# A change to a kernel

A Trainium2 kernel in raw Bass. Each change is traced through the code before it is run; then its result is given, and at the end why.

## The inputs

From the reference program:

~~~python
kernel_name = 'mk_rec_standalone_d1_rec_r8_88d6e7'
~~~

The reference program's inputs, by name, type and shape:

~~~text
r_visual: float32 [2048, 256]
r_user_id: int32 [2048]
r_hour: int32 [2048]
r_scale: float32 [2048, 1]
r_gender: int32 [2048]
r_age: int32 [2048]
r_attribute: int32 [2048]
L0_rec_user_emb: float32 [125000, 64]
L0_rec_hour_emb: float32 [24, 64]
L0_rec_gender_emb: float32 [2, 64]
L0_rec_age_emb: float32 [8, 64]
L0_rec_attr_emb: float32 [40, 64]
L0_rec_visu_w: float32 [64, 256]
L0_rec_visu_b: float32 [64]
L0_rec_fm_w: float32 [2, 125074]
L0_rec_fm_b: float32 [2]
L0_rec_w1: float32 [512, 384]
L0_rec_b1: float32 [512]
L0_rec_w2: float32 [512, 512]
L0_rec_b2: float32 [512]
L0_rec_w3: float32 [2, 512]
L0_rec_b3: float32 [2]
~~~

## The kernel

This version passes the check below. Parts that the changes do not touch are left out, as marked.

~~~python
import concourse.bass as bass
from concourse import mybir
from contextlib import ExitStack
P = 128
ROWS = 2048
GROUP = 256
TILES_PER_GROUP = GROUP // P
GROUPS = ROWS // GROUP
TILES = ROWS // P
EMB = 64
VIS = 256
HIDDEN = 512
HALF = HIDDEN // 2
KT = HIDDEN // P
FIELD_SIZES = (24, 2, 8, 40)
LOOKUP = sum(FIELD_SIZES)
BIAS_ROWS = 2
ROWS_A = LOOKUP + BIAS_ROWS
ROWS_B = LOOKUP - FIELD_SIZES[0]
USERS = 125000
VOCAB = USERS + LOOKUP
TAB_COLS = 2 * EMB + 4
SMALL = 4
REST_COLS = EMB + SMALL
FM_COLS = TAB_COLS + REST_COLS
ALONE = TILES - 2
FOLD_COLS = 2 * P
EARLY_COLS = FOLD_COLS + 3
VISW_COLS = 2 * EMB + 1
ADDED_TILES = 2
def rec_program(nc, visual, user_ids, lookup_inputs, scale_cols, user_emb, fm_user, hidden1_w, fold_w,
# ... lines 32 to 36 left out
    ALU = mybir.AluOpType
    ACT = mybir.ActivationFunctionType
    ctx = ExitStack()
    with ctx:
        def sb(name, shape, dt=fp32):
            return ctx.enter_context(nc.sbuf_tensor(name, shape, dt))
        def pb(name, shape, dt=fp32):
            return ctx.enter_context(nc.psum_tensor(name, shape, dt))
        def sem(name):
            return ctx.enter_context(nc.semaphore(name))
        def r(ap):
            return ap.bitcast(fp32r)
# ... lines 49 to 59 left out
        visb = visw_in[:, 2 * EMB:VISW_COLS]
        ident = sb("ident", [P, P])
# ... lines 62 to 85 left out
        user_rows = sb("user_rows", [P, TILES, EMB])
# ... lines 87 to 94 left out
        xa_hi = sb("xa_hi", [P, 2, GROUP])
        xa_lo = sb("xa_lo", [P, 2, GROUP])
# ... lines 97 to 127 left out
        ps_xa = pb("ps_xa", [P, 512])
        ps_h = [pb(f"ps_h{j}", [P, 2, GROUP]) for j in range(2)]
        ps_fm = pb("ps_fm", [P, 512])
        ps_l2 = [pb(f"ps_l2_{j}", [P, HIDDEN]) for j in range(4)]
        ids_in = sem("ids_in")
        early_in = sem("early_in")
        fold_in = sem("fold_in")
        bias_in = sem("bias_in")
        visw_in_done = sem("visw_in_done")
        ident_in = sem("ident_in")
        tab_in = sem("tab_in")
        lookups_in = [sem(f"lookups_in{g}") for g in range(GROUPS)]
        visual_in = [sem(f"visual_in{g}") for g in range(GROUPS)]
        w1_in = sem("w1_in")
        w2_in = [sem(f"w2_in{k}") for k in range(KT)]
        out_rows_in = sem("out_rows_in")
        scale_c_in = sem("scale_c_in")
        user_in = [sem(f"user_in{g}") for g in range(GROUPS)]
        fm_rows_in = sem("fm_rows_in")
        out_done = sem("out_done")
        dve_step = sem("dve_step")
        act_step = sem("act_step")
        emb_idx_ready = sem("emb_idx_ready")
        fm_idx_ready = sem("fm_idx_ready")
        tables_tanh = sem("tables_tanh")
        fold_done = sem("fold_done")
        fold_hi_done = sem("fold_hi_done")
        fold_lo_done = sem("fold_lo_done")
        w1_hi_done = sem("w1_hi_done")
        w1_lo_done = sem("w1_lo_done")
        w2_hi_done = [sem(f"w2_hi_done{k}") for k in range(KT)]
        w2_lo_done = [sem(f"w2_lo_done{k}") for k in range(KT)]
        tab_signed = sem("tab_signed")
        tab_done = sem("tab_done")
# ... lines 162 to 173 left out
        vis_lo_done = sem("vis_lo_done")
        vis_ready = sem("vis_ready")
        vis_rest_done = sem("vis_rest_done")
        vis_summed = sem("vis_summed")
        xa_ready = sem("xa_ready")
        xa_hi_done = sem("xa_hi_done")
        xa_lo_done = sem("xa_lo_done")
        h_ready = sem("h_ready")
        first_ready = sem("first_ready")
# ... lines 183 to 206 left out
        def tiles(g):
            return slice(g * TILES_PER_GROUP, (g + 1) * TILES_PER_GROUP)
        def codes(g):
            return lookup_in[:, g, 0, :]
        def scales(g):
            return lookup_in[:, g, 1, :].bitcast(fp32)
        def fold_bank(half):
            return (ps_fm, ps_l2[2])[half][:, 0:HALF]
        def xa_bank(g):
            return ps_fm if g == 1 else ps_xa
        def inputs_of(g):
            return xa_bank(g)[:, GROUP:2 * GROUP]
        def first_bank(m):
            return ps_h[m][:, 0, :] if m < 2 else ps_l2[3][:, (m - 2) * GROUP:(m - 1) * GROUP]
        def first_part(n):
            return (ps_h[n][:, 0, :], slice(n, n + 1)) if n < 2 else (ps_l2[3][:], slice(2, 4))
        def last_half(half):
            return ps_l2[(3, 0)[half]][:, half * HALF:(half + 1) * HALF]
        block = ctx.enter_context(nc.Block())
        @block.sync
        def _(sp):
            def group_in(g):
                sp.dma_start(vis_in[:, g], visual[:, g]).then_inc(visual_in[g], 16)
                sp.dma_start(lookup_in[:, g], lookup_inputs[:, g]).then_inc(lookups_in[g], 16)
            def w2_chunk(k):
                sp.dma_start(w2_raw[:, k, :], w2[:, k, :]).then_inc(w2_in[k], 16)
            sp.dma_start(ids[:], user_ids).then_inc(ids_in, 16)
            sp.dma_start(early[:], early_in_dram).then_inc(early_in, 16)
            sp.dma_start(fold_w_sb[:], fold_w).then_inc(fold_in, 16)
            sp.dma_start(visw_in[:], visu_w).then_inc(visw_in_done, 16)
            group_in(0)
            sp.dma_start(w1_raw[:], hidden1_w).then_inc(w1_in, 16)
            sp.dma_start(ident[:], identity).then_inc(ident_in, 16)
            sp.dma_start(vis_in[:, 1], visual[:, 1]).then_inc(visual_in[1], 16)
            w2_chunk(0)
            w2_chunk(1)
            w2_chunk(2)
            w2_chunk(3)
            sp.dma_start(lookup_in[:, 1], lookup_inputs[:, 1]).then_inc(lookups_in[1], 16)
            sp.dma_start(tab[:], lookup_tables).then_inc(tab_in, 16)
            sp.dma_start(scale_c[:], scale_cols).then_inc(scale_c_in, 16)
            sp.dma_start(out_b[:], out_rows.rearrange("(a j) n -> a j n", a=1)
                         .to_broadcast([P, 3, HIDDEN])).then_inc(out_rows_in, 16)
            for g in range(2, GROUPS):
                group_in(g)
            sp.wait_ge(probs_done, 3)
            sp.dma_start(out, probs[:]).then_inc(out_done, 16)
            sp.wait_ge(out_done, 16)
        @block.gpsimd
        def _(pool):
            def gather_users(lo, hi):
                for t in range(lo, hi):
                    nc.gpsimd.indirect_dma_start(
                        out=user_rows[:, t, :], out_offset=None, in_=user_emb,
                        in_offset=bass.IndirectOffsetOnAxis(ap=emb_idx[:, t:t + 1], axis=0),
                    ).then_inc(user_in[t // TILES_PER_GROUP], 16)
            nc.gpsimd.memset(fold_bias[:], 0.0).then_inc(bias_zeroed, 1)
            pool.wait_ge(emb_idx_ready, 1)
            gather_users(0, 4)
            pool.wait_ge(w2_in[KT - 1], 16)
            gather_users(4, TILES)
            pool.wait_ge(fm_idx_ready, 1)
            for t in range(TILES):
                nc.gpsimd.indirect_dma_start(
                    out=fm_rows[:, t, :], out_offset=None, in_=fm_user,
                    in_offset=bass.IndirectOffsetOnAxis(ap=fm_idx[:, t:t + 1], axis=0),
                ).then_inc(fm_rows_in, 16)
            for g in range(GROUPS):
                pool.wait_ge(user_in[g], 16 * TILES_PER_GROUP)
                pool.wait_ge(fm_face_done, g + 1)
                nc.gpsimd.tensor_tensor(out=fm_rest[:, tiles(g), :], in0=fm_small[:, tiles(g), SMALL:SMALL + EMB],
                                        in1=user_rows[:, tiles(g), :], op=ALU.add).then_inc(users_added, 1)
                pool.wait_ge(users_added, g + 1)
                pool.wait_ge(fm_taken, g + 1)
                nc.gpsimd.tensor_tensor(out=fm_total[:, tiles(g), :], in0=fm_sum[:, tiles(g), :],
                                        in1=fm_rest[:, tiles(g), :], op=ALU.add).then_inc(totals_ready, 1)
            both = lambda x: x.rearrange("p (t a) -> p t a", a=1).to_broadcast([P, ALONE, 2])
            pool.wait_ge(dots_done, ALONE)
            pool.wait_ge(base_done, 1)
            nc.gpsimd.tensor_tensor(out=logits[:], in0=mlp[:, 0:ALONE, :], in1=base[:, 0:ALONE, :],
                                    op=ALU.add).then_inc(early_logits, 1)
            pool.wait_ge(early_top, 1)
            nc.gpsimd.tensor_tensor(out=shifted[:], in0=logits[:], in1=both(top[:]),
                                    op=ALU.subtract).then_inc(logits_shifted, 1)
            pool.wait_ge(exp_done, 1)
            nc.gpsimd.tensor_tensor(out=denom[:, 0:ALONE], in0=expd[:, 0:ALONE, 0], in1=expd[:, 0:ALONE, 1],
                                    op=ALU.add).then_inc(early_sums, 1)
            pool.wait_ge(early_inv, 1)
            nc.gpsimd.tensor_tensor(out=probs[:, 0:ALONE, :], in0=expd[:, 0:ALONE, :], in1=both(inv[:, 0:ALONE]),
                                    op=ALU.mult).then_inc(probs_done, 1)
        @block.scalar
        def _(act):
            def round_scale(g, parity):
                act.wait_ge(lookups_in[g], 16)
                if g >= 2:
                    act.wait_ge(scale_merged, g - 1)
                nc.scalar.activation(scale_signed[:, parity, :].bitcast(fp32r), scales(g), ACT.Copy,
                                     scale=sign_of).then_inc(scale_rounded, 1)
            def visual_hi(g, parity):
                act.wait_ge(visual_in[g], 16)
                nc.scalar.activation(r(vis_hi[:, parity, :, :]), vis_in[:, g], ACT.Copy).then_inc(vis_hi_done, 1)
            def projection_rest(g):
                act.wait_ge(vis_ready, g + 1)
                if g >= 1:
                    act.wait_ge(vis_summed, g)
                nc.scalar.activation(vis_rest[EMB:P, :], xa_bank(g)[0:EMB, 0:GROUP],
                                     ACT.Copy).then_inc(vis_rest_done, 1)
            def inputs_hi(g, parity):
                act.wait_ge(xa_ready, g + 1)
                act.wait_ge(vis_summed, g + 1)
                nc.scalar.activation(r(xa_hi[:, parity, :]), inputs_of(g), ACT.Identity,
                                     bias=visb).then_inc(xa_hi_done, 1)
            def fm_scale(g, parity):
                act.wait_ge(fm_ready, g + 1)
                ps = ps_fm[:, 0:TILES_PER_GROUP * FM_COLS].rearrange("p (t c) -> p t c", c=FM_COLS)
                nc.scalar.activation(fm_small[:, tiles(g), :], ps[:, :, 2 * EMB:FM_COLS], ACT.Copy)
                for t in range(TILES_PER_GROUP):
                    tile = g * TILES_PER_GROUP + t
                    last = nc.scalar.activation(face_scaled[:, parity, t, :], ps[:, t, 0:EMB], ACT.Copy,
                                                scale=scale_c[:, tile:tile + 1])
                last.then_inc(fm_face_done, 1)
            def user_norms(g):
                act.wait_ge(user_in[g], 16 * TILES_PER_GROUP)
                for t in range(g * TILES_PER_GROUP, (g + 1) * TILES_PER_GROUP):
                    last = nc.scalar.activation(norm_out[:, t, :], user_rows[:, t, :], ACT.Square,
                                                accum_out=user_norm[:, t:t + 1])
                last.then_inc(user_norm_done, 1)
            def total_norms(g):
                act.wait_ge(totals_ready, g + 1)
                for t in range(g * TILES_PER_GROUP, (g + 1) * TILES_PER_GROUP):
                    last = nc.scalar.activation(total_out[:, t, :], fm_total[:, t, :], ACT.Square,
                                                accum_out=sum_sq[:, t:t + 1])
                last.then_inc(sum_sq_done, 1)
            def hidden_hi(g, parity, j):
                act.wait_ge(h_ready, (g - 1) * 2 + j + 1)
                nc.scalar.activation(r(h_hi[:, parity, 2 * j:2 * j + 2, :]), ps_h[j][:],
                                     ACT.Relu).then_inc(h_hi_done, 1)
            def first_hi(n):
                bank, ks = first_part(n)
                act.wait_ge(first_ready, n + 1)
                nc.scalar.activation(r(h_hi[:, 0, ks, :]).rearrange("p k r -> p (k r)"), bank,
                                     ACT.Relu).then_inc(first_hi_done, 1)
            def seed(tile):
                if tile >= 4:
                    act.wait_ge(dots_done, tile - 3)
                elif tile == 2:
                    act.wait_ge(fold_lo_done, 2)
                else:
                    act.wait_ge(first_lo_done, 3)
                nc.scalar.activation(ps_l2[tile % 4][:], b2_b, ACT.Copy).then_inc(l2_seeded, 1)
            def fold_half_hi(half):
                act.wait_ge(fold_done, half + 1)
                hc = slice(half * HALF, (half + 1) * HALF)
                nc.scalar.activation(r(fold_hi[:, hc]), fold_bank(half), ACT.Copy).then_inc(fold_hi_done, 1)
            def w2_split(k):
                act.wait_ge(w2_in[k], 16)
                nc.scalar.activation(r(w2_hi[:, k, :]), w2_raw[:, k, :], ACT.Copy).then_inc(w2_hi_done[k], 1)
            act.wait_ge(bias_zeroed, 1)
            nc.scalar.dma_start(fold_bias[LOOKUP:LOOKUP + 1, :], bias1).then_inc(bias_in, 16)
            act.wait_ge(early_in, 16)
            nc.scalar.activation(fold_t[EMB:P, 0, :], fold_t[EMB:P, 0, :], ACT.Tanh)
            nc.scalar.activation(fold_t[:, 1, :], fold_t[:, 1, :], ACT.Tanh).then_inc(tables_tanh, 1)
            act.wait_ge(visw_in_done, 16)
            nc.scalar.activation(r(visw_hi), visw, ACT.Copy).then_inc(visw_hi_done, 1)
            fold_half_hi(0)
            visual_hi(0, 0)
            round_scale(0, 0)
            fold_half_hi(1)
            projection_rest(0)
            act.wait_ge(w1_in, 16)
            nc.scalar.activation(r(w1_hi[:]), w1_raw[:], ACT.Copy).then_inc(w1_hi_done, 1)
            visual_hi(1, 1)
            inputs_hi(0, 0)
            w2_split(0)
            first_hi(0)
            first_hi(1)
            w2_split(1)
            first_hi(2)
            w2_split(2)
            w2_split(3)
            projection_rest(1)
            round_scale(1, 1)
            inputs_hi(1, 1)
            act.wait_ge(tab_in, 16)
            nc.scalar.activation(tab[:, 0:EMB], tab[:, 0:EMB], ACT.Tanh).then_inc(act_step, 1)
            act.wait_ge(act_step, 1)
            nc.scalar.activation(norm_sink[:, 0, :], tab[0:ROWS_A, EMB:2 * EMB], ACT.Square,
                                 accum_out=tab[0:ROWS_A, 2 * EMB + 2:2 * EMB + 3])
            nc.scalar.activation(norm_sink[:, 1, :], tab[0:ROWS_A, 0:EMB], ACT.Square,
                                 accum_out=tab[0:ROWS_A, 2 * EMB + 3:2 * EMB + 4]).then_inc(act_step, 1)
            act.wait_ge(act_step, 2)
            nc.scalar.activation(r(tab_all[:, 0:TAB_COLS]), tab[:], ACT.Copy, scale=sign_of).then_inc(tab_signed, 1)
            visual_hi(2, 0)
            act.wait_ge(out_rows_in, 16)
            seed(2)
            hidden_hi(1, 1, 0)
# ... lines 403 to 407 left out
            for g in range(1, GROUPS - 2):
                parity = g % 2
                inputs_hi(g + 1, 1 - parity)
                visual_hi(g + 2, parity)
                round_scale(g + 2, parity)
                if g == 1:
                    act.wait_ge(scale_c_in, 16)
                    fm_scale(0, 0)
                else:
                    if g == 2:
                        seed(6)
# ... lines 419 to 443 left out
            total_norms(GROUPS - 1)
            act.wait_ge(logits_shifted, 1)
            nc.scalar.activation(expd[:, 0:ALONE, :], shifted[:], ACT.Exp).then_inc(exp_done, 1)
            for n in range(2):
                act.wait_ge(alone_low, n + 1)
                nc.scalar.activation(expd[:, ALONE + n, :], negated[:, n, :], ACT.Exp, bias=lowest[:, n:n + 1],
                                     scale=-1.0, accum_out=denom[:, ALONE + n:ALONE + n + 1]).then_inc(alone_exp, 1)
        @block.vector
        def _(dve):
            linked = [0]
            def link(ins):
                linked[0] += 1
                ins.then_inc(dve_step, 1)
                dve.wait_ge(dve_step, linked[0])
            def merge_scale(g, parity):
                dve.wait_ge(scale_rounded, g + 1)
                nc.vector.scalar_tensor_tensor(out=scale_part[:, parity, :], in0=scales(g), scalar=rest_of,
                                               in1=scale_signed[:, parity, :], op0=ALU.mult,
                                               op1=ALU.add).then_inc(scale_merged, 1)
            def plain_hot(g, parity):
                nc.vector.tensor_scalar(r(hot[:, parity, :]), codes(g), code_of, None,
                                        ALU.is_equal).then_inc(plain_ready, 1)
            def scaled_hot(g, parity):
                dve.wait_ge(scale_merged, g + 1)
                nc.vector.scalar_tensor_tensor(out=r(hot_scaled[:, parity, :]), in0=codes(g), scalar=code_of,
                                               in1=scale_part[:, parity, :], op0=ALU.is_equal,
                                               op1=ALU.mult).then_inc(hots_ready, 1)
            def make_hots(g, parity):
                merge_scale(g, parity)
                plain_hot(g, parity)
                scaled_hot(g, parity)
            def visual_lo(g, parity):
                dve.wait_ge(vis_hi_done, g + 1)
                nc.vector.tensor_tensor(r(vis_lo[:, parity, :, :]), vis_in[:, g], vis_hi[:, parity, :, :],
                                        ALU.subtract).then_inc(vis_lo_done, 1)
            def sum_projection(g):
                dve.wait_ge(vis_rest_done, g + 1)
                nc.vector.tensor_tensor(out=inputs_of(g)[EMB:P, :], in0=xa_bank(g)[EMB:P, 0:GROUP],
                                        in1=vis_rest[EMB:P, :], op=ALU.add).then_inc(vis_summed, 1)
            def inputs_lo(g, parity):
                dve.wait_ge(xa_hi_done, g + 1)
                nc.vector.scalar_tensor_tensor(out=r(xa_lo[:, parity, :]), in0=inputs_of(g), scalar=visb,
                                               in1=xa_hi[:, parity, :], op0=ALU.add,
                                               op1=ALU.subtract).then_inc(xa_lo_done, 1)
            def hidden_lo(g, parity, j):
                dve.wait_ge(h_hi_done, (g - 1) * 2 + j + 1)
                nc.vector.scalar_tensor_tensor(out=r(h_lo[:, parity, 2 * j:2 * j + 2, :]), in0=ps_h[j][:],
                                               scalar=0.0, in1=h_hi[:, parity, 2 * j:2 * j + 2, :],
                                               op0=ALU.max, op1=ALU.subtract).then_inc(h_lo_done, 1)
            def first_lo(n):
                bank, ks = first_part(n)
                dve.wait_ge(first_hi_done, n + 1)
                nc.vector.scalar_tensor_tensor(out=r(h_lo[:, 0, ks, :]).rearrange("p k r -> p (k r)"), in0=bank,
                                               scalar=0.0, in1=h_hi[:, 0, ks, :].rearrange("p k r -> p (k r)"),
                                               op0=ALU.max, op1=ALU.subtract).then_inc(first_lo_done, 1)
            def fm_take(g, parity):
                dve.wait_ge(fm_face_done, g + 1)
                ps = ps_fm[:, 0:TILES_PER_GROUP * FM_COLS].rearrange("p (t c) -> p t c", c=FM_COLS)
                nc.vector.tensor_tensor(out=fm_sum[:, tiles(g), :], in0=ps[:, :, EMB:2 * EMB],
                                        in1=face_scaled[:, parity, :, :], op=ALU.add).then_inc(fm_taken, 1)
            def output_dots(tile):
                dve.wait_ge(l2_ready, tile + 1)
                rows = ps_l2[tile % 4][:]
                if tile < ADDED_TILES:
                    link(nc.vector.tensor_tensor(out=hidden2[:, tile, :], in0=rows, in1=b2_b, op=ALU.add))
                    rows = hidden2[:, tile, :]
                nc.vector.scalar_tensor_tensor(
                    out=dot_sink[:, tile % 4, :], in0=rows, scalar=0.0, in1=w3_diff[:], op0=ALU.max, op1=ALU.mult,
                    accum_out=mlp[:, tile, 0:1]).then_inc(dots_done, 1)
            def fold_half_lo(half):
                dve.wait_ge(fold_hi_done, half + 1)
                hc = slice(half * HALF, (half + 1) * HALF)
                nc.vector.tensor_tensor(r(fold_lo[:, hc]), fold_bank(half), fold_hi[:, hc],
                                        ALU.subtract).then_inc(fold_lo_done, 1)
            def w2_rest(k):
                dve.wait_ge(w2_hi_done[k], 1)
                nc.vector.tensor_tensor(r(w2_lo[:, k, :]), w2_raw[:, k, :], w2_hi[:, k, :],
                                        ALU.subtract).then_inc(w2_lo_done[k], 1)
            nc.vector.memset(warm[:], 0.0).then_inc(warm_zeroed, 1)
            nc.vector.memset(mlp[:], 0.0)
            nc.vector.memset(half_dots[:], 0.0)
            dve.wait_ge(ids_in, 16)
            for n, (size, idx, ready) in enumerate(((USERS, emb_idx, emb_idx_ready), (VOCAB, fm_idx, fm_idx_ready))):
                link(nc.vector.tensor_scalar(id_neg[:, n, :], ids[:], 0.0, float(size), ALU.is_lt, ALU.mult))
                link(nc.vector.tensor_tensor(id_wrap[:, n, :], id_neg[:, n, :], ids[:], ALU.add))
                nc.vector.tensor_scalar(idx[:], id_wrap[:, n, :], 0.0, float(size - 1), ALU.max,
                                        ALU.min).then_inc(ready, 1)
            dve.wait_ge(fold_marked, 1)
            dve.wait_ge(bias_in, 16)
            for half in range(2):
                nc.vector.tensor_copy(out=fold_bank(half),
                                      in_=fold_bias[:, half * HALF:(half + 1) * HALF]).then_inc(fold_seeded, 1)
            dve.wait_ge(visw_hi_done, 1)
            nc.vector.tensor_tensor(r(visw_lo), visw, visw_hi,
                                    ALU.subtract).then_inc(visw_lo_done, 1)
            fold_half_lo(0)
            visual_lo(0, 0)
            merge_scale(0, 0)
            scaled_hot(0, 0)
            fold_half_lo(1)
            sum_projection(0)
            dve.wait_ge(w1_hi_done, 1)
            nc.vector.tensor_tensor(r(w1_lo[:]), w1_raw[:], w1_hi[:], ALU.subtract).then_inc(w1_lo_done, 1)
            visual_lo(1, 1)
            inputs_lo(0, 0)
            w2_rest(0)
            first_lo(0)
            first_lo(1)
            w2_rest(1)
            first_lo(2)
            w2_rest(2)
            w2_rest(3)
            sum_projection(1)
            merge_scale(1, 1)
            scaled_hot(1, 1)
            inputs_lo(1, 1)
            plain_hot(0, 0)
            plain_hot(1, 1)
            visual_lo(2, 0)
            dve.wait_ge(tab_signed, 1)
            nc.vector.scalar_tensor_tensor(out=r(tab_all[:, 0:EMB]), in0=tab[:, 0:EMB], scalar=rest_of,
                                           in1=tab_all[:, 0:EMB], op0=ALU.mult, op1=ALU.add).then_inc(tab_done, 1)
            nc.vector.tensor_tensor(r(tab_all[:, TAB_COLS:FM_COLS]), tab[:, EMB:TAB_COLS],
                                    tab_all[:, EMB:TAB_COLS], ALU.subtract).then_inc(tab_done, 1)
            hidden_lo(1, 1, 0)
            hidden_lo(1, 1, 1)
# ... lines 570 to 572 left out
            for g in range(1, GROUPS - 2):
                parity = g % 2
                inputs_lo(g + 1, 1 - parity)
                if g == 1:
                    dve.wait_ge(out_rows_in, 16)
                    link(nc.vector.tensor_tensor(w3_diff[:], w3_b[:, 0, :], w3_b[:, 1, :], ALU.subtract))
                    visual_lo(3, 1)
                    fm_take(0, 0)
                    plain_hot(2, 0)
                    output_dots(0)
                    output_dots(1)
                else:
                    output_dots(2 * g)
                    visual_lo(g + 2, parity)
# ... lines 587 to 615 left out
            dve.wait_ge(sum_sq_done, GROUPS)
            link(nc.vector.tensor_tensor(norms[:, 3, :], sum_sq[:], norms[:, 2, :], ALU.subtract))
            for j in range(2):
                last = nc.vector.scalar_tensor_tensor(out=base[:, :, j], in0=norms[:, 3, :], scalar=0.5,
                                                      in1=base_lin[:, :, j], op0=ALU.mult, op1=ALU.add)
            last.then_inc(base_done, 1)
            output_dots(TILES - 3)
            def alone_shift(n, added):
                link(nc.vector.scalar_tensor_tensor(out=negated[:, n, :], in0=mlp[:, ALONE + n, :], scalar=-1.0,
                                                    in1=added, op0=ALU.mult, op1=ALU.subtract))
                nc.vector.tensor_tensor(lowest[:, n:n + 1], negated[:, n, 0:1], negated[:, n, 1:2],
                                        ALU.min).then_inc(alone_low, 1)
            def alone_probs(n):
                dve.wait_ge(alone_exp, n + 1)
                link(nc.vector.reciprocal(inv[:, ALONE + n:ALONE + n + 1], denom[:, ALONE + n:ALONE + n + 1]))
                nc.vector.tensor_scalar(probs[:, ALONE + n, :], expd[:, ALONE + n, :],
                                        inv[:, ALONE + n:ALONE + n + 1], None,
                                        ALU.mult).then_inc(probs_done, 1)
# ... lines 634 to 638 left out
            for half in range(2):
                hc = slice(half * HALF, (half + 1) * HALF)
                if half:
                    dve.wait_ge(early_sums, 1)
                    nc.vector.reciprocal(inv[:, 0:ALONE], denom[:, 0:ALONE]).then_inc(early_inv, 1)
                    dve.wait_ge(half_done, 1)
                    link(nc.vector.tensor_tensor(last_base[:], base[:, TILES - 1, :], half_dots[:], ALU.add))
                dve.wait_ge(l2_ready, TILES - 1 + half + 1)
                nc.vector.scalar_tensor_tensor(
                    out=dot_sink[:, 3, hc], in0=last_half(half), scalar=0.0, in1=w3_diff[:, hc],
                    op0=ALU.max, op1=ALU.mult,
                    accum_out=(mlp[:, TILES - 1, 0:1] if half else half_dots[:, 0:1])).then_inc(half_done, 1)
            dve.wait_ge(half_done, 2)
            alone_shift(1, last_base[:])
            alone_probs(0)
            alone_probs(1)
        @block.tensor
        def _(pe):
            def project(g, parity):
                passes = [(x, k) for x in (vis_hi, vis_lo) for k in range(2)]
                for n, (x, k) in enumerate(passes):
                    if n == 0:
                        pe.wait_ge(vis_hi_done, g + 1)
                    elif n == 2:
                        pe.wait_ge(vis_lo_done, g + 1)
                    last = nc.tensor.matmul(xa_bank(g)[:, 0:GROUP], r(visw_both[:, k, :]), r(x[:, parity, k, :]),
                                            start=(n == 0), stop=(n == len(passes) - 1))
                last.then_inc(vis_ready, 1)
            def transpose_users(g):
                pe.wait_ge(user_in[g], 16 * TILES_PER_GROUP)
                pe.wait_ge(vis_rest_done, g + 1)
                for t in range(TILES_PER_GROUP):
                    last = nc.tensor.matmul(inputs_of(g)[0:EMB, t * P:(t + 1) * P],
                                            user_rows[:, g * TILES_PER_GROUP + t, :], ident[:],
                                            start=True, stop=True, is_transpose=True)
                last.then_inc(xa_ready, 1)
            def layer1_tables(m, parity, start=True):
                o = ps_h[m // 2][:, m % 2, :]
                mc = slice(m * P, (m + 1) * P)
                nc.tensor.matmul(o, r(fold_hi[:, mc]), r(hot_scaled[:, parity, :]), start=start, stop=False)
                nc.tensor.matmul(o, r(fold_lo[0:ROWS_A, mc]), r(hot_scaled[0:ROWS_A, parity, :]),
                                 start=False, stop=False)
            def layer1_hi(m, parity):
                o = ps_h[m // 2][:, m % 2, :]
                mc = slice(m * P, (m + 1) * P)
                nc.tensor.matmul(o, r(w1_hi[:, mc]), r(xa_hi[:, parity, :]), start=False, stop=False)
                nc.tensor.matmul(o, r(w1_lo[:, mc]), r(xa_hi[:, parity, :]), start=False, stop=False)
            def layer1_lo(m, parity, stop=True):
                last = nc.tensor.matmul(ps_h[m // 2][:, m % 2, :], r(w1_hi[:, m * P:(m + 1) * P]),
                                        r(xa_lo[:, parity, :]), start=False, stop=stop)
                if m % 2 == 1:
                    last.then_inc(h_ready, 1)
            def layer1(g, parity):
                pe.wait_ge(hots_ready, g + 1)
                pe.wait_ge(xa_lo_done, g + 1)
                for m in range(KT):
                    layer1_tables(m, parity)
                    layer1_hi(m, parity)
                    layer1_lo(m, parity)
            def lookups(g, parity):
                pe.wait_ge(plain_ready, g + 1)
                if g >= 1:
                    pe.wait_ge(fm_taken, g)
                for t in range(TILES_PER_GROUP):
                    o = ps_fm[:, t * FM_COLS:(t + 1) * FM_COLS]
                    h = r(hot[:, parity, t * P:(t + 1) * P])
                    last = nc.tensor.matmul(o, h, r(tab_all[:]), start=True, stop=True)
                last.then_inc(fm_ready, 1)
            def layer2(g, parity, t, users=None):
                tile = 2 * g + t
                if tile >= ADDED_TILES:
                    pe.wait_ge(l2_seeded, tile - ADDED_TILES + 1)
                o = ps_l2[tile % 4][:]
                tc = slice(t * P, (t + 1) * P)
                for k in range(KT):
                    if t == 0 and k % 2 == 0:
                        pe.wait_ge(h_lo_done, (g - 1) * 2 + k // 2 + 1)
                    hi = r(h_hi[:, parity, k, tc])
                    nc.tensor.matmul(o, hi, r(w2_hi[:, k, :]), start=(k == 0 and tile < ADDED_TILES), stop=False,
                                     skip_group_check=True)
                    nc.tensor.matmul(o, hi, r(w2_lo[:, k, :]), start=False, stop=False, skip_group_check=True)
                    last = nc.tensor.matmul(o, r(h_lo[:, parity, k, tc]), r(w2_hi[:, k, :]), start=False,
                                            stop=(k == KT - 1), skip_group_check=True)
                    if k == 0 and users is not None:
                        transpose_users(users)
                last.then_inc(l2_ready, 1)
            def first_layer2():
                for k in range(KT):
                    part = min(k, 2) + 1
                    pe.wait_ge(first_hi_done, part)
                    pe.wait_ge(w2_hi_done[k], 1)
                    for t in range(TILES_PER_GROUP):
                        nc.tensor.matmul(ps_l2[t][:], r(h_hi[:, 0, k, t * P:(t + 1) * P]), r(w2_hi[:, k, :]),
                                         start=(k == 0), stop=False)
                    pe.wait_ge(first_lo_done, part)
                    for t in range(TILES_PER_GROUP):
                        nc.tensor.matmul(ps_l2[t][:], r(h_lo[:, 0, k, t * P:(t + 1) * P]), r(w2_hi[:, k, :]),
                                         start=False, stop=False)
                transpose_users(1)
                for k in range(KT):
                    pe.wait_ge(w2_lo_done[k], 1)
                    for t in range(TILES_PER_GROUP):
                        last = nc.tensor.matmul(ps_l2[t][:], r(h_hi[:, 0, k, t * P:(t + 1) * P]), r(w2_lo[:, k, :]),
                                                start=False, stop=(k == KT - 1))
                        if k == KT - 1:
                            last.then_inc(l2_ready, 1)
            def last_layer2(half):
                pe.wait_ge(l2_seeded, TILES - ADDED_TILES + half)
                hc = slice(half * HALF, (half + 1) * HALF)
                tc = slice(P, 2 * P)
                o = last_half(half)
                for k in range(KT):
                    hi = r(h_hi[:, 1, k, tc])
                    nc.tensor.matmul(o, hi, r(w2_hi[:, k, hc]), start=False, stop=False, skip_group_check=True)
                    nc.tensor.matmul(o, hi, r(w2_lo[:, k, hc]), start=False, stop=False, skip_group_check=True)
                    last = nc.tensor.matmul(o, r(h_lo[:, 1, k, tc]), r(w2_hi[:, k, hc]), start=False,
                                            stop=(k == KT - 1), skip_group_check=True)
                last.then_inc(l2_ready, 1)
            def keep_warm(count, bank):
                for _ in range(count):
                    last = nc.tensor.matmul(bank, warm[:, 0:P], warm[:], start=True, stop=True)
                return last
            pe.wait_ge(warm_zeroed, 1)
            keep_warm(1, ps_fm[:])
            keep_warm(1, ps_l2[2][:]).then_inc(fold_marked, 1)
            keep_warm(8, ps_l2[3][:])
            pe.wait_ge(fold_seeded, 2)
            pe.wait_ge(tables_tanh, 1)
            pe.wait_ge(fold_in, 16)
            for half in range(2):
                hc = slice(half * HALF, (half + 1) * HALF)
                for n in range(2):
                    last = nc.tensor.matmul(fold_bank(half), fold_t[:, n, :], fold_w_sb[:, n, hc], start=False,
                                            stop=(n == 1), skip_group_check=True)
                last.then_inc(fold_done, 1)
            keep_warm(3, ps_l2[0][:])
            pe.wait_ge(visw_lo_done, 1)
            project(0, 0)
            keep_warm(2, ps_l2[0][:])
            pe.wait_ge(hots_ready, 1)
            for m in range(KT):
                pe.wait_ge(fold_lo_done, m // 2 + 1)
                nc.tensor.matmul(first_bank(m), r(fold_hi[:, m * P:(m + 1) * P]), r(hot_scaled[:, 0, :]),
                                 start=(m < 3), stop=False)
                nc.tensor.matmul(first_bank(m), r(fold_lo[0:ROWS_A, m * P:(m + 1) * P]),
                                 r(hot_scaled[0:ROWS_A, 0, :]), start=False, stop=False)
            pe.wait_ge(ident_in, 16)
            transpose_users(0)
            project(1, 1)
            pe.wait_ge(w1_lo_done, 1)
            pe.wait_ge(xa_hi_done, 1)
            for m in range(2):
                nc.tensor.matmul(first_bank(m), r(w1_hi[:, m * P:(m + 1) * P]), r(xa_hi[:, 0, :]), start=False,
                                 stop=False)
                nc.tensor.matmul(first_bank(m), r(w1_lo[:, m * P:(m + 1) * P]), r(xa_hi[:, 0, :]), start=False,
                                 stop=False)
            pe.wait_ge(xa_lo_done, 1)
            for m in range(KT):
                if m >= 2:
                    nc.tensor.matmul(first_bank(m), r(w1_hi[:, m * P:(m + 1) * P]), r(xa_hi[:, 0, :]), start=False,
                                     stop=False)
                    nc.tensor.matmul(first_bank(m), r(w1_lo[:, m * P:(m + 1) * P]), r(xa_hi[:, 0, :]), start=False,
                                     stop=False)
                last = nc.tensor.matmul(first_bank(m), r(w1_hi[:, m * P:(m + 1) * P]), r(xa_lo[:, 0, :]),
                                        start=False, stop=(m != 2))
                if m != 2:
                    last.then_inc(first_ready, 1)
            first_layer2()
            layer1(1, 1)
            project(2, 0)
            for g in range(1, GROUPS - 2):
                parity = g % 2
                layer2(g, parity, 0, users=(2 if g == 1 else None))
                if g == 1:
                    pe.wait_ge(tab_done, 2)
                    lookups(0, 0)
                else:
                    lookups(g, parity)
                layer1(g + 1, 1 - parity)
                project(g + 2, parity)
                if g == 1:
                    lookups(1, 1)
# ... lines 821 to 830 left out
def kernel(r_visual, r_user_id, r_hour, r_scale, r_gender, r_age, r_attribute, L0_rec_user_emb,
# ... lines 832 to 899 left out
    aps = [nc.dram_tensor(name, a.shape, mybir.dt.from_np(a.dtype), kind="ExternalInput").ap()
           for name, a in arrays.items()]
    out = nc.dram_tensor("out", (P, TILES, 2), mybir.dt.float32, kind="ExternalOutput").ap()
# ... lines 903 to 906 left out
~~~

## The check

Each version is built for the chip and then run in the instruction-level simulator with its race detector on. The run must end, and the outputs must be finite and agree with the reference within bounds. A version can fail by a data race, a semaphore race, a deadlock, NaN or inf, wrong values, a read of memory that it has not written, or a refusal by the build. The simulator fills memory that was never written with NaN and refuses most reads of bytes that still belong to an earlier tile.

## Change 1, to the kernel above

~~~diff
--- before.py
+++ after.py
@@ -143,6 +143,8 @@
         out_rows_in = sem("out_rows_in")
         scale_c_in = sem("scale_c_in")
         user_in = [sem(f"user_in{g}") for g in range(GROUPS)]
+        first_user_in = sem("first_user_in")
+        first_xa_ready = sem("first_xa_ready")
         fm_rows_in = sem("fm_rows_in")
         out_done = sem("out_done")
         dve_step = sem("dve_step")
@@ -259,7 +261,7 @@
                     nc.gpsimd.indirect_dma_start(
                         out=user_rows[:, t, :], out_offset=None, in_=user_emb,
                         in_offset=bass.IndirectOffsetOnAxis(ap=emb_idx[:, t:t + 1], axis=0),
-                    ).then_inc(user_in[t // TILES_PER_GROUP], 16)
+                    ).then_inc(first_user_in if t == 0 else user_in[t // TILES_PER_GROUP], 16)
             nc.gpsimd.memset(fold_bias[:], 0.0).then_inc(bias_zeroed, 1)
             pool.wait_ge(emb_idx_ready, 1)
             gather_users(0, 4)
@@ -272,7 +274,11 @@
                     in_offset=bass.IndirectOffsetOnAxis(ap=fm_idx[:, t:t + 1], axis=0),
                 ).then_inc(fm_rows_in, 16)
             for g in range(GROUPS):
-                pool.wait_ge(user_in[g], 16 * TILES_PER_GROUP)
+                if g == 0:
+                    pool.wait_ge(first_user_in, 16)
+                    pool.wait_ge(user_in[0], 16)
+                else:
+                    pool.wait_ge(user_in[g], 16 * TILES_PER_GROUP)
                 pool.wait_ge(fm_face_done, g + 1)
                 nc.gpsimd.tensor_tensor(out=fm_rest[:, tiles(g), :], in0=fm_small[:, tiles(g), SMALL:SMALL + EMB],
                                         in1=user_rows[:, tiles(g), :], op=ALU.add).then_inc(users_added, 1)
@@ -312,9 +318,15 @@
                 nc.scalar.activation(vis_rest[EMB:P, :], xa_bank(g)[0:EMB, 0:GROUP],
                                      ACT.Copy).then_inc(vis_rest_done, 1)
             def inputs_hi(g, parity):
-                act.wait_ge(xa_ready, g + 1)
+                act.wait_ge(xa_ready, g)
                 act.wait_ge(vis_summed, g + 1)
                 nc.scalar.activation(r(xa_hi[:, parity, :]), inputs_of(g), ACT.Identity,
+                                     bias=visb).then_inc(xa_hi_done, 1)
+            def first_inputs_hi(t):
+                tc = slice(t * P, (t + 1) * P)
+                act.wait_ge(first_xa_ready, t + 1)
+                act.wait_ge(vis_summed, 1)
+                nc.scalar.activation(r(xa_hi[:, 0, tc]), inputs_of(0)[:, tc], ACT.Identity,
                                      bias=visb).then_inc(xa_hi_done, 1)
             def fm_scale(g, parity):
                 act.wait_ge(fm_ready, g + 1)
@@ -326,7 +338,11 @@
                                                 scale=scale_c[:, tile:tile + 1])
                 last.then_inc(fm_face_done, 1)
             def user_norms(g):
-                act.wait_ge(user_in[g], 16 * TILES_PER_GROUP)
+                if g == 0:
+                    act.wait_ge(first_user_in, 16)
+                    act.wait_ge(user_in[0], 16)
+                else:
+                    act.wait_ge(user_in[g], 16 * TILES_PER_GROUP)
                 for t in range(g * TILES_PER_GROUP, (g + 1) * TILES_PER_GROUP):
                     last = nc.scalar.activation(norm_out[:, t, :], user_rows[:, t, :], ACT.Square,
                                                 accum_out=user_norm[:, t:t + 1])
@@ -376,7 +392,8 @@
             act.wait_ge(w1_in, 16)
             nc.scalar.activation(r(w1_hi[:]), w1_raw[:], ACT.Copy).then_inc(w1_hi_done, 1)
             visual_hi(1, 1)
-            inputs_hi(0, 0)
+            first_inputs_hi(0)
+            first_inputs_hi(1)
             w2_split(0)
             first_hi(0)
             first_hi(1)
@@ -481,9 +498,15 @@
                 nc.vector.tensor_tensor(out=inputs_of(g)[EMB:P, :], in0=xa_bank(g)[EMB:P, 0:GROUP],
                                         in1=vis_rest[EMB:P, :], op=ALU.add).then_inc(vis_summed, 1)
             def inputs_lo(g, parity):
-                dve.wait_ge(xa_hi_done, g + 1)
+                dve.wait_ge(xa_hi_done, g + 2)
                 nc.vector.scalar_tensor_tensor(out=r(xa_lo[:, parity, :]), in0=inputs_of(g), scalar=visb,
                                                in1=xa_hi[:, parity, :], op0=ALU.add,
+                                               op1=ALU.subtract).then_inc(xa_lo_done, 1)
+            def first_inputs_lo(t):
+                tc = slice(t * P, (t + 1) * P)
+                dve.wait_ge(xa_hi_done, t + 1)
+                nc.vector.scalar_tensor_tensor(out=r(xa_lo[:, 0, tc]), in0=inputs_of(0)[:, tc], scalar=visb,
+                                               in1=xa_hi[:, 0, tc], op0=ALU.add,
                                                op1=ALU.subtract).then_inc(xa_lo_done, 1)
             def hidden_lo(g, parity, j):
                 dve.wait_ge(h_hi_done, (g - 1) * 2 + j + 1)
@@ -544,8 +567,9 @@
             sum_projection(0)
             dve.wait_ge(w1_hi_done, 1)
             nc.vector.tensor_tensor(r(w1_lo[:]), w1_raw[:], w1_hi[:], ALU.subtract).then_inc(w1_lo_done, 1)
+            first_inputs_lo(0)
             visual_lo(1, 1)
-            inputs_lo(0, 0)
+            first_inputs_lo(1)
             w2_rest(0)
             first_lo(0)
             first_lo(1)
@@ -654,16 +678,24 @@
             alone_probs(1)
         @block.tensor
         def _(pe):
-            def project(g, parity):
+            def project(g, parity, part=range(4)):
                 passes = [(x, k) for x in (vis_hi, vis_lo) for k in range(2)]
-                for n, (x, k) in enumerate(passes):
+                for n, (x, k) in list(enumerate(passes))[part[0]:part[-1] + 1]:
                     if n == 0:
                         pe.wait_ge(vis_hi_done, g + 1)
                     elif n == 2:
                         pe.wait_ge(vis_lo_done, g + 1)
                     last = nc.tensor.matmul(xa_bank(g)[:, 0:GROUP], r(visw_both[:, k, :]), r(x[:, parity, k, :]),
                                             start=(n == 0), stop=(n == len(passes) - 1))
-                last.then_inc(vis_ready, 1)
+                if part[-1] == len(passes) - 1:
+                    last.then_inc(vis_ready, 1)
+            def first_transpose(t):
+                pe.wait_ge((first_user_in, user_in[0])[t], 16)
+                pe.wait_ge(vis_rest_done, 1)
+                if t:
+                    pe.wait_ge(xa_lo_done, t)
+                nc.tensor.matmul(inputs_of(0)[0:EMB, t * P:(t + 1) * P], user_rows[:, t, :], ident[:],
+                                 start=True, stop=True, is_transpose=True).then_inc(first_xa_ready, 1)
             def transpose_users(g):
                 pe.wait_ge(user_in[g], 16 * TILES_PER_GROUP)
                 pe.wait_ge(vis_rest_done, g + 1)
@@ -690,7 +722,7 @@
                     last.then_inc(h_ready, 1)
             def layer1(g, parity):
                 pe.wait_ge(hots_ready, g + 1)
-                pe.wait_ge(xa_lo_done, g + 1)
+                pe.wait_ge(xa_lo_done, g + 2)
                 for m in range(KT):
                     layer1_tables(m, parity)
                     layer1_hi(m, parity)
@@ -783,16 +815,18 @@
                 nc.tensor.matmul(first_bank(m), r(fold_lo[0:ROWS_A, m * P:(m + 1) * P]),
                                  r(hot_scaled[0:ROWS_A, 0, :]), start=False, stop=False)
             pe.wait_ge(ident_in, 16)
-            transpose_users(0)
-            project(1, 1)
+            first_transpose(0)
+            project(1, 1, range(0, 2))
+            first_transpose(1)
+            project(1, 1, range(2, 4))
             pe.wait_ge(w1_lo_done, 1)
-            pe.wait_ge(xa_hi_done, 1)
+            pe.wait_ge(xa_hi_done, 2)
             for m in range(2):
                 nc.tensor.matmul(first_bank(m), r(w1_hi[:, m * P:(m + 1) * P]), r(xa_hi[:, 0, :]), start=False,
                                  stop=False)
                 nc.tensor.matmul(first_bank(m), r(w1_lo[:, m * P:(m + 1) * P]), r(xa_hi[:, 0, :]), start=False,
                                  stop=False)
-            pe.wait_ge(xa_lo_done, 1)
+            pe.wait_ge(xa_lo_done, 2)
             for m in range(KT):
                 if m >= 2:
                     nc.tensor.matmul(first_bank(m), r(w1_hi[:, m * P:(m + 1) * P]), r(xa_hi[:, 0, :]), start=False,
~~~

### Trace

**Step 1. The diff, hunk by hunk.**
- Two new semaphores, `first_user_in` and `first_xa_ready`.
- `gather_users`: the gather of tile 0 now increments `first_user_in`. Tile 1 still goes to `user_in[0]`.
- Pool group loop: for g=0 it waits on `first_user_in` 16 and `user_in[0]` 16.
- `inputs_hi`: the `xa_ready` threshold goes from g+1 to g. New `first_inputs_hi(t)` handles 128 columns of `xa_hi[:, 0]` and increments `xa_hi_done`.
- `user_norms`: same split wait for g=0.
- Scalar body: `inputs_hi(0, 0)` becomes two half calls.
- `inputs_lo`: the `xa_hi_done` threshold becomes g+2. New `first_inputs_lo(t)` increments `xa_lo_done`.
- Vector body: `first_inputs_lo(0)` before `visual_lo(1, 1)`, `first_inputs_lo(1)` after it.
- Tensor: `project` takes a `part`. New `first_transpose(t)`. `layer1` waits `xa_lo_done` at g+2. The first-group body interleaves transposes with the halves of `project(1, 1)`. The waits on `xa_hi_done` and `xa_lo_done` become 2.

**Step 2. Gather semaphores.** `gather_users(0, 4)` issues t=0..3. t=0 gives `first_user_in` 16, t=1 gives `user_in[0]` 16, and t=2,3 give `user_in[1]` 32. Could a wait still ask `user_in[0]` for 32, which now never comes? The printed waits are the Pool loop and `user_norms` (both split at g=0), `first_transpose(t)`, which asks each of the two for 16, and `transpose_users(g)`, printed with g=1 and g=2. `transpose_users(0)` is removed. At t=15 the index is 7 and group 7 still reaches 32. Each of the two g=0 semaphores now has one DMA, and a wait for 16 is that DMA's full increment, so no partial count of another DMA can meet it. The Trainium skill's DMA page says exactly that only the full 16 means all data landed.

**Step 3. `project` slices.** `part=range(4)` yields `[0:4]`. `range(0, 2)` yields n=0,1. `range(2, 4)` yields n=2,3. `enumerate` runs before the slice, so n keeps its real value: `start` only at n=0, `stop` only at n=3. `last.then_inc(vis_ready, 1)` runs only if `part[-1] == 3`, so `project(1, 1)` increments once, to 2, as `projection_rest(1)` needs. The wait `n == 0` sits in the first half and `n == 2` in the second.

Is the open accumulation harmed by the transpose between the halves? The accumulation is in `xa_bank(1)`, which is `ps_fm`; the transpose writes `inputs_of(0)`, in `ps_xa`. By the Trainium skill's PSUM page, `first_mm` clears bits only in the bank containing its output, so the bits of `ps_fm` stay. `ps_fm` held the fold; both `fold_lo_done` waits in the loop above precede the project on this queue.

**Step 4. Deadlock among the three engines.** Scalar order: `projection_rest(0)`, w1 split, `visual_hi(1, 1)`, `first_inputs_hi(0)`, `first_inputs_hi(1)`, `w2_split(0)`. Vector order: `sum_projection(0)`, w1 rest, `first_inputs_lo(0)`, `visual_lo(1, 1)`, `first_inputs_lo(1)`. Tensor order: T0, project n=0,1, T1, project n=2,3.
- T0 needs the gather and `vis_rest_done` 1, from `projection_rest(0)`. Met.
- `first_inputs_hi(0)` needs `first_xa_ready` 1 and `vis_summed` 1, the latter from `sum_projection(0)`. Met.
- `first_inputs_lo(0)` needs `xa_hi_done` 1. Met.
- project n=0 needs `vis_hi_done` 2; `visual_hi(1, 1)` comes ahead of the half calls on its queue. Met.
- T1 needs `xa_lo_done` 1. `first_inputs_lo(0)` gives it before `visual_lo(1, 1)`, so T1 does not depend on later vector work.
- `first_inputs_hi(1)` needs `first_xa_ready` 2, from T1.
- project n=2 needs `vis_lo_done` 2, from `visual_lo(1, 1)`, which needs only `vis_hi_done` 2.
- `first_inputs_lo(1)` needs `xa_hi_done` 2. Then the tensor waits for 2 and 2 are met.

No circle.

**Step 5. Bank accesses in `ps_xa`.** Could T1 write the bank while Scalar or Vector reads columns 256:384? T1 waits `xa_lo_done` 1, whose increment is attached to `first_inputs_lo(0)`; that in turn waited for `first_inputs_hi(0)` to finish. Both readers are done. `first_inputs_hi(1)` follows T1 by `first_xa_ready` 2. `first_inputs_lo(1)` follows it by `xa_hi_done` 2. So Scalar and Vector also never read the bank together: hi(1) comes after T1, which comes after lo(0).

T0 against `sum_projection(0)`: T0 writes partitions 0:64, while the sum reads and writes 64:128. These are different quadrants, which the PSUM page says do not collide. T0 against `projection_rest(0)`, which reads 0:64: ordered by `vis_rest_done` 1. T1's `start=True` clears bits, not data, so columns 256:384 and the projection sum survive.

**Step 6. Shifted counts later.** `xa_ready`: `transpose_users(1)` makes it 1, `transpose_users(2)` makes it 2. `inputs_hi(1)` waits 1, `inputs_hi(2)` waits 2, and group 7 waits 7. Aligned. `xa_hi_done`: first halves 1, 2; group 1 gives 3; `inputs_lo(1)` waits 3, `inputs_lo(6)` waits 8. Aligned. `xa_lo_done`: group 1 gives 3; `layer1(1, 1)` waits 3; `layer1(2)` waits 4. All increments of each semaphore come from one engine's in-order queue, so no threshold can be met by a different increment. Other direct waits on these semaphores, if any, lie in left-out lines; nothing printed suggests one.

**Step 7. Reuse of the buffers.** `project(2, 0)` rewrites `ps_xa` after `layer1(1, 1)`, which waits `xa_lo_done` 3, so `first_inputs_lo(1)` is done. `inputs_hi(2, 0)` rewrites `xa_hi[:, 0]` after `xa_ready` 2, posted by tensor work behind the group-0 matmuls; matmuls complete in program order. `inputs_lo(2, 0)` waits `xa_hi_done` 4, behind the same. Ordered.

**Step 8. Operands and coverage.** The halves cover columns 0:128 and 128:256 of `xa_hi` and `xa_lo`, written before the tensor reads all 256 under counts of 2. `first_inputs_lo` has one PSUM tensor input, one SBUF tensor and the pointer `visb`, all starting at partition 0. Writes carry the `r(...)` view that matmuls read. `visb` arrived under `visw_in_done`, which Scalar waited for directly and Vector through `visw_hi_done`. T0 and T1 read `ident` after `ident_in` 16. Two more semaphores stay under the 256 on the core, of which some are reserved, by the printed list.

**Step 9. Weighing.** No fault was found. The riskiest access is T1's write into `ps_xa` while the other engines consume the first half; `pe.wait_ge(xa_lo_done, t)` closes it, and placing `first_inputs_lo(0)` before `visual_lo(1, 1)` keeps that wait satisfiable. The remaining doubt is an unseen wait on `xa_ready` or `user_in[0]`. The forecast is that the version passes.

Verdict before the run: it passes the check (chance of passing: 91 in 100).

### Result

The version passed the check. It also gave the right result on a Trainium2 chip.

## Why change 1 passed

A near version failed with a data race:

~~~text
PsumBankConflict: PSUM bank conflict (core 0): Activation READ(ps_xa) and the earlier PE WRITE(ps_xa) both use PSUM bank 0, partitions 0-31, and nothing orders them: the earlier instruction is PE instruction #35 and engine Activation is only synchronized with PE instructions through #32.
Prior Instruction I-830 :  PE Matmult wait:S[vis_rest_done]>=1 out=[dt.float32@ps_xa_set+384:[[512, 64], [1, 128]]] in=[dt.float32@ident_set:[[128, 128], [1, 128]], dt.float32@user_rows_set+64:[[1024, 128], [1, 64]]] start_tensor_calc=True stop_tensor_calc=True is_transpose=True tile_size=(128, 64) tile_position=(0, 0)  update:S[first_xa_ready]++1
[cut]
~~~

From that version to this one:

~~~diff
--- before.py
+++ after.py
@@ -568,6 +568,6 @@
             dve.wait_ge(w1_hi_done, 1)
             nc.vector.tensor_tensor(r(w1_lo[:]), w1_raw[:], w1_hi[:], ALU.subtract).then_inc(w1_lo_done, 1)
+            first_inputs_lo(0)
             visual_lo(1, 1)
-            first_inputs_lo(0)
             first_inputs_lo(1)
             w2_rest(0)
@@ -693,4 +693,6 @@
                 pe.wait_ge((first_user_in, user_in[0])[t], 16)
                 pe.wait_ge(vis_rest_done, 1)
+                if t:
+                    pe.wait_ge(xa_lo_done, t)
                 nc.tensor.matmul(inputs_of(0)[0:EMB, t * P:(t + 1) * P], user_rows[:, t, :], ident[:],
                                  start=True, stop=True, is_transpose=True).then_inc(first_xa_ready, 1)
~~~

The easiest place to break was the second half-transpose. `first_transpose(1)` writes `inputs_of(0)[0:EMB, P:2 * P]` in `ps_xa`, the same bank and partitions that `first_inputs_hi(0)` and `first_inputs_lo(0)` read for the first half. The columns differ, but the PSUM page's rule is bank × quadrant, not address.

The line that keeps it right is `pe.wait_ge(xa_lo_done, t)` under `if t:`. At t=1 it waits for `first_inputs_lo(0)`, which itself waited `xa_hi_done` 1, so both readers have finished.

The near version lacks that wait. Its message names the pair: the PE write at `ps_xa_set+384` (256 + 128, so t=1, showing a wait on `vis_rest_done` and none on `xa_lo_done`) and an Activation read of `ps_xa`, bank 0, partitions 0-31, with nothing ordering them. The reader is likely `first_inputs_hi(0)`, since `first_inputs_hi(1)` would have waited for `first_xa_ready` 2, which that write posts.

Moving `first_inputs_lo(0)` ahead of `visual_lo(1, 1)` lets the wait be met sooner. It is not what removes a cycle: `visual_lo(1, 1)` needs only `vis_hi_done` 2, which `visual_hi(1, 1)` supplies before either half call. In the old kernel one `transpose_users(0)` finished before `xa_ready` let any reader start.

The trace in hindsight. Step 5 decided it: it ordered T1 behind both first-half readers through `xa_lo_done` 1, the ordering the near version lacked.

Step 9 is false where it says that placing `first_inputs_lo(0)` before `visual_lo(1, 1)` "keeps that wait satisfiable". With the old order the wait would still be met, since `visual_lo(1, 1)` needs `vis_hi_done` 2 from `visual_hi(1, 1)`, queued before the half calls; step 4 lists that very dependency. That combination was not run.

Steps 6 and 9 left open an unseen wait on the renumbered semaphores in left-out lines. The pass settles that no such wait broke the check.

To carry over. When one PSUM producer is split into halves in the same bank and quadrant so that readers start between them, check that the second write waits for every reader of the first half, because the conflict goes by bank and quadrant even when the columns are disjoint.
